# Two-layer graph network with residual layer norms: streamed adjacency tiles in three sweeps, with a planned order of products, tile slots and PSUM banks

A Trainium2 kernel in raw Bass, reviewed for correctness before it was run.

## The reference

~~~python
import numpy as np
import jax
import jax.numpy as jnp
def _softmax(x, axis=-1):
    return jax.nn.softmax(x, axis=axis)
def _gelu(x):
    return jax.nn.gelu(x, approximate=True)
def _silu(x):
    return jax.nn.silu(x)
def _sigmoid(x):
    return jax.nn.sigmoid(x)
def _layernorm(x, axis=-1, eps=1e-05):
    m = jnp.mean(x, axis=axis, keepdims=True)
    v = jnp.var(x, axis=axis, keepdims=True)
    return (x - m) / jnp.sqrt(v + eps)
def _scatter_add(tgt, idx, src, axis=0):
    return tgt.at[idx].add(src)
def _segment_sum(src, seg, n):
    return jax.ops.segment_sum(src, seg, n)
kernel_name = 'mk_adj_resnorm_d2_adj_r2_c3e8ef'
def setup_inputs(seed: int=0):
    np.random.seed(seed)
    _w = jnp.asarray
    def _rec_inputs():
        import jax
        import jax.numpy as jnp
        _gk = jax.random.key(seed)
        x = -0.000929 + 1 * jax.random.normal(jax.random.fold_in(_gk, 1), (8192, 128), jnp.float32)
        _a = jax.random.bernoulli(jax.random.fold_in(_gk, 2), 0.000244141, (8192, 8192))
        _a = jnp.logical_or(_a, jnp.swapaxes(_a, -1, -2))
        _a = jnp.logical_or(_a, jnp.eye(8192, dtype=bool))
        _af = _a.astype(jnp.float32)
        _af = _af * jax.random.uniform(jax.random.fold_in(_gk, 3), (8192, 8192), jnp.float32, 0.05, 1)
        adj = _af
        return (x, adj)
    x, adj = _rec_inputs()
    def _L0_gnn_setup():
        import jax, jax.numpy as jnp
        import numpy as np
        OVERFLOW_MARGIN = 1e-08
        N, D, OUT = (4096, 128, 128)
        key = jax.random.key(seed)
        k1, k2, k3 = jax.random.split(key, 3)
        values = jax.random.normal(k1, (N, D), dtype=jnp.float32)
        adjacency = jax.random.uniform(k2, (N, N), dtype=jnp.float32)
        W = jax.random.normal(k3, (D, OUT), dtype=jnp.float32) * 0.05
        b = jnp.zeros((OUT,), dtype=jnp.float32)
        return {'values': values, 'adjacency': adjacency, 'W': W, 'b': b}
    _L0_gnn_all = _L0_gnn_setup()
    _L0_gnn_in = {k: v for k, v in _L0_gnn_all.items() if k in ('W', 'b')}
    del _L0_gnn_all
    def _L1_gnn_setup():
        import jax, jax.numpy as jnp
        import numpy as np
        N = 8192
        C = 128
        F = 128
        key = jax.random.key(seed)
        k1, k2, k3, k4 = jax.random.split(key, 4)
        X = jax.random.normal(k1, (N, C), dtype=jnp.float32)
        adj = jax.random.uniform(k2, (N, N), dtype=jnp.float32)
        W = jax.random.normal(k3, (C, F), dtype=jnp.float32) * 0.05
        b = jax.random.normal(k4, (F,), dtype=jnp.float32) * 0.05
        return {'X': X, 'adj': adj, 'W': W, 'b': b}
    _L1_gnn_all = _L1_gnn_setup()
    _L1_gnn_in = {k: v for k, v in _L1_gnn_all.items() if k in ('W', 'b')}
    del _L1_gnn_all
    return {'x': x, 'adj': adj, 'L0_gnn_W': _L0_gnn_in['W'], 'L0_gnn_b': _L0_gnn_in['b'], 'L1_gnn_W': _L1_gnn_in['W'], 'L1_gnn_b': _L1_gnn_in['b']}
def reference(x, adj, L0_gnn_W, L0_gnn_b, L1_gnn_W, L1_gnn_b):
    import jax
    import jax.numpy as jnp
    def _L0_gnn_ref(values, adjacency, W, b):
        import jax, jax.numpy as jnp
        import numpy as np
        OVERFLOW_MARGIN = 1e-08
        N, D, OUT = (4096, 128, 128)
        fc_sc = values @ W + b
        d = jnp.sum(adjacency, axis=1)
        d_inv_sqrt = 1.0 / (jnp.sqrt(d) + OVERFLOW_MARGIN)
        laplacian = adjacency * d_inv_sqrt[:, None] * d_inv_sqrt[None, :]
        return laplacian @ fc_sc
    def _L1_gnn_ref(X, adj, W, b):
        import jax, jax.numpy as jnp
        import numpy as np
        N = 8192
        C = 128
        F = 128
        adj_hat = adj + jnp.eye(adj.shape[0], dtype=adj.dtype)
        d_inv_sqrt = 1.0 / jnp.sqrt(jnp.sum(adj_hat, axis=1))
        adj_norm = adj_hat * d_inv_sqrt[:, None] * d_inv_sqrt[None, :]
        out = adj_norm @ (X @ W) + b
        return jax.nn.relu(out)
    x = _layernorm(x + _L0_gnn_ref(x, adj, L0_gnn_W, L0_gnn_b), axis=-1)
    x = _layernorm(x + _L1_gnn_ref(x, adj, L1_gnn_W, L1_gnn_b), axis=-1)
    return x
_drawn_inputs = setup_inputs
def setup_inputs(seed=0):
    import zlib
    import numpy as np
    out = dict(_drawn_inputs(seed))
    spreads = {'L0_gnn_b': (0.0, 0.1)}
    factors = {}
    for name, (base, spread) in spreads.items():
        noise = np.random.default_rng([zlib.crc32(name.encode()), seed]).standard_normal(out[name].shape)
        drawn = base * np.exp(spread * noise) if base else spread * noise
        out[name] = jnp.asarray(drawn.astype(out[name].dtype))
    for name, factor in factors.items():
        out[name] = (out[name] * factor).astype(out[name].dtype)
    return out
~~~

## The kernel

A first version; none has passed the check yet.

The kernel reads the adjacency matrix in 512 by 512 tiles. A first sweep gathers row sums and already does every layer 0 product whose features are known, keeping tiles near the diagonal until their column is scaled. A second sweep finishes layer 0 from the last row upward and does the right half of layer 1 from the same tiles, and a third sweep does the left half. Python functions plan the step order, assign each load to one of 14 tile slots (four lent from `feat1` during sweep 1) and assign accumulation groups to six PSUM banks. The engines are then ordered by counted semaphores.

~~~python
from contextlib import ExitStack
import concourse.bass as bass
from concourse import mybir
P = 128
N = 8192
T = 512
Q = T // P
NB = N // T
TILE = Q * T
NEAR = 3
OWN_SLOTS = 10
LENT_SLOTS = 4
BANKS = 6
DEFER = 2
ALU = mybir.AluOpType
ACT = mybir.ActivationFunctionType
AX = mybir.AxisListType
F32 = mybir.dt.float32
def plan():
    loads = [(1, i, j) for i in range(NB) for j in range(NB)]
    loads += [(2, i, j) for i in reversed(range(NB - 1)) for j in reversed(range(i + 1, NB))]
    loads += [(3, i, j) for i in reversed(range(NB)) for j in reversed(range(i + 1))]
    number = {key: n for n, key in enumerate(loads)}
    steps = []
    def product(layer, sweep, i, j):
        steps.append(("product", layer, number[(sweep, i, j)], i, j))
    def scaled(i):
        for k in range(min(NEAR, i) + 1):
            product(0, 1, i - k, i)
    for i in range(NB):
        for j in range(i):
            if j == min(DEFER, i - 1):
                scaled(i - 1)
            product(0, 1, i, j)
        steps += [("features0", i), ("degree", i)]
    scaled(NB - 1)
    for sweep, i, j in loads[NB * NB:]:
        if sweep == 2 and j > i + NEAR:
            product(0, sweep, i, j)
        product(1, sweep, i, j)
    last0 = {}
    last1 = {}
    count = 0
    for s in steps:
        if s[0] == "product":
            (last0 if s[1] == 0 else last1)[s[3]] = count
            if s[1] == 1:
                last1.setdefault(("need", s[4]), count)
            count += 1
    before = {}
    turn0 = -1
    for i in reversed(range(NB)):
        need = last1[("need", i)]
        turn0 = min(max(last0[i] + 2, turn0 + 2), need)
        before.setdefault(turn0, []).append(("turn0", i))
        before.setdefault(min(turn0 + 2, need), []).append(("turn1", i))
        before.setdefault(min(turn0 + 3, need), []).append(("features1", i))
    for i in range(NB):
        before.setdefault(last1[i] + 2, []).append(("turn_out", i))
    out = []
    count = 0
    for s in steps:
        if s[0] == "product":
            out += before.pop(count, [])
            count += 1
        out.append(s)
    for at in sorted(before):
        out += before[at]
    return loads, out
def place(loads, steps):
    last_step = [-1] * len(loads)
    free_at = list(range(len(loads)))
    newest = 0
    unit = 0
    for s in steps:
        if s[0] == "product":
            newest = max(newest, s[2])
            free_at[s[2]] = newest
            last_step[s[2]] = unit
            unit += 1
    slots = OWN_SLOTS + LENT_SLOTS
    holds = [None] * slots
    slot_of, before = [], []
    for n, (sweep, _, _) in enumerate(loads):
        usable = range(slots if sweep == 1 else OWN_SLOTS)
        s = min(usable, key=lambda s: (-1 if holds[s] is None else free_at[holds[s]], s))
        assert holds[s] is None or free_at[holds[s]] < n
        slot_of.append(s)
        before.append(holds[s])
        holds[s] = n
    return slot_of, before, last_step
def groups(steps):
    first, last, kind_of = {}, {}, []
    unit = 0
    for s in steps:
        if s[0] == "product":
            _, layer, load, i, j = s
            g = (("early0" if j <= i + NEAR else "late0") if layer == 0 else ("right1" if j > i else "left1"), i)
            first.setdefault(g, unit)
            last[g] = unit
            kind_of.append(g)
            unit += 1
    bank, turn = {}, {}
    ends = [-1] * BANKS
    used = [0] * BANKS
    for g in sorted(first, key=lambda g: first[g]):
        b = min(range(BANKS), key=lambda b: ends[b])
        assert ends[b] < first[g]
        bank[g], turn[g] = b, used[b]
        ends[b] = last[g]
        used[b] += 1
    return kind_of, first, last, bank, turn
def gnn_kernel(
    nc: bass.Bass,
    x_rows: bass.AP,
    x_cols: bass.AP,
    adj_tiles: bass.AP,
    w0: bass.AP,
    b0: bass.AP,
    w1: bass.AP,
    b1: bass.AP,
    out: bass.AP,
    x1_rows: bass.AP,
):
    loads, steps = plan()
    slot_of, held_before, last_product = place(loads, steps)
    group_of, first, last, bank_of, bank_turn = groups(steps)
    SLOTS = OWN_SLOTS + LENT_SLOTS
    with ExitStack() as ctx:
        def sb(name, shape):
            return ctx.enter_context(nc.sbuf_tensor(name, shape, F32))
        def sem(name):
            return ctx.enter_context(nc.semaphore(name))
        sums_t = sb("sums_t", [P, NB, T])
        feat0 = sb("feat0", [P, NB * Q, P])
        feat1 = sb("feat1", [P, NB * Q, P])
        own = sb("own", [P, OWN_SLOTS, TILE])
        lent = feat1[:, :, :].rearrange("p (s a) f -> p s (a f)", s=LENT_SLOTS)
        scratch = sb("scratch", [P, 8 * T])
        run = scratch[:, 0:TILE]
        rowsum = scratch[:, 4 * T:5 * T]
        x_t = scratch[:, 5 * T:7 * T].rearrange("p (r n) -> p r n", r=2)
        biased = scratch[:, 7 * T:8 * T].rearrange("p (q f) -> p q f", q=Q)
        y_t = scratch[:, 0:2 * T].rearrange("p (r n) -> p r n", r=2)
        z = scratch[:, 2 * T:3 * T].rearrange("p (q f) -> p q f", q=Q)
        x1_back = scratch[:, 3 * T:5 * T].rearrange("p (r q f) -> p r q f", r=2, q=Q)
        o = scratch[:, 5 * T:7 * T].rearrange("p (r q f) -> p r q f", r=2, q=Q)
        x_in = sb("x_in", [P, 2, Q, P])
        h = sb("h", [P, Q, P])
        x1 = sb("x1", [P, Q, P])
        x1_t = sb("x1_t", [P, T])
        w0_sb = sb("w0_sb", [P, P])
        w1_sb = sb("w1_sb", [P, P])
        b0_sb = sb("b0_sb", [P, P])
        b1_sb = sb("b1_sb", [P, P])
        ident = sb("ident", [P, P])
        ones = sb("ones", [P, 1])
        scale = sb("scale", [P, NB, 2, Q])
        deg = sb("deg", [P, 2, Q])
        root = sb("root", [P, 2, Q])
        inv = sb("inv", [P, 2, Q])
        margin = sb("margin", [P, 2, Q])
        stats = sb("stats", [P, Q, 6])
        moments = sb("moments", [P, Q, 2])
        var = sb("var", [P, Q])
        sdev = sb("sdev", [P, Q])
        rstd = sb("rstd", [P, Q])
        def tile(n, q):
            s = slot_of[n]
            return (own[:, s, q * T:(q + 1) * T] if s < OWN_SLOTS
                    else lent[:, s - OWN_SLOTS, q * T:(q + 1) * T])
        def whole(n):
            s = slot_of[n]
            return own[:, s, :] if s < OWN_SLOTS else lent[:, s - OWN_SLOTS, :]
        acc = [ctx.enter_context(nc.psum_tensor(f"acc{b}", [P, T], F32)) for b in range(BANKS)]
        turned = ctx.enter_context(nc.psum_tensor("turned", [P, T], F32))
        mixed = ctx.enter_context(nc.psum_tensor("mixed", [P, T], F32))
        turned_q = turned[:, :].rearrange("p (q f) -> p q f", q=Q)
        mixed_q = mixed[:, :].rearrange("p (q f) -> p q f", q=Q)
        tile_landed = [sem(f"tile_landed{s}") for s in range(SLOTS)]
        bank_emptied = [sem(f"bank_emptied{b}") for b in range(BANKS)]
        const_landed = sem("const_landed")
        x_t_landed = [sem(f"x_t_landed{r}") for r in range(2)]
        x_landed = [sem(f"x_landed{r}") for r in range(2)]
        x1_back_landed = [sem(f"x1_back_landed{r}") for r in range(2)]
        zeroed = sem("zeroed")
        ident_ready = sem("ident_ready")
        consts_ready = sem("consts_ready")
        products_done = sem("products_done")
        tile_summed = sem("tile_summed")
        row_folded = sem("row_folded")
        mixed0_done = sem("mixed0_done")
        mixed0_used = sem("mixed0_used")
        degree_done = sem("degree_done")
        deg_ready = sem("deg_ready")
        root_ready = sem("root_ready")
        scale_ready = sem("scale_ready")
        feat0_ready = sem("feat0_ready")
        sums0_ready = sem("sums0_ready")
        late_sums0_ready = sem("late_sums0_ready")
        sums1_ready = sem("sums1_ready")
        turn0_done = sem("turn0_done")
        h_ready = sem("h_ready")
        var_ready = sem("var_ready")
        sdev_ready = sem("sdev_ready")
        x1_ready = sem("x1_ready")
        turn1_done = sem("turn1_done")
        x1_t_ready = sem("x1_t_ready")
        mixed1_done = sem("mixed1_done")
        feat1_ready = sem("feat1_ready")
        x1_stored = sem("x1_stored")
        y_t_ready = sem("y_t_ready")
        turn_out_done = sem("turn_out_done")
        z_ready = sem("z_ready")
        out_ready = sem("out_ready")
        out_stored = [sem(f"out_stored{r}") for r in range(2)]
        dve_step = sem("dve_step")
        def nth_up(i):
            return NB - 1 - i
        landings = []
        seen = [0] * SLOTS
        for n in range(len(loads)):
            seen[slot_of[n]] += 1
            landings.append(seen[slot_of[n]])
        norms = [(s[0], s[1]) for s in steps if s[0] in ("turn0", "turn_out")]
        norm_at = {key: n for n, key in enumerate(norms)}
        block = ctx.enter_context(nc.Block())
        @block.sync
        def _(sp):
            for dst, src in ((w0_sb[:, :], w0), (w1_sb[:, :], w1),
                             (b0_sb[:, :], b0.partition_broadcast(P)), (b1_sb[:, :], b1.partition_broadcast(P))):
                sp.dma_start(dst, src).then_inc(const_landed, 16)
            for n, (sweep, i, j) in enumerate(loads):
                if sweep == 1 and j == 0:
                    if i >= 2:
                        sp.wait_ge(mixed0_done, i - 1)
                    sp.dma_start(x_t[:, i % 2, :], x_cols[:, i * T:(i + 1) * T]).then_inc(x_t_landed[i % 2], 16)
                m = held_before[n]
                if m is not None:
                    if loads[m][0] == 1:
                        sp.wait_ge(tile_summed, m + 1)
                    if last_product[m] >= 0:
                        sp.wait_ge(products_done, last_product[m] + 1)
                sp.dma_start(whole(n), adj_tiles[i, j]).then_inc(tile_landed[slot_of[n]], 16)
        @block.gpsimd
        def _(pool):
            nc.gpsimd.memset(ident[:, :], 0.0).then_inc(zeroed, 1)
            pool.wait_ge(zeroed, 1)
            nc.gpsimd.affine_select(out=ident[:, :], in_=ident[:, :], compare_op=ALU.not_equal, fill=1.0,
                                    base=0, pattern=[[-1, P]], channel_multiplier=1).then_inc(ident_ready, 1)
            def load_x(i):
                r = nth_up(i) % 2
                pool.dma_start(x_in[:, r], x_rows[i]).then_inc(x_landed[r], 16)
            def load_x1(i):
                r = nth_up(i) % 2
                pool.dma_start(x1_back[:, r], x1_rows[i]).then_inc(x1_back_landed[r], 16)
            load_x(NB - 1)
            load_x(NB - 2)
            for i in reversed(range(NB)):
                pool.wait_ge(x1_ready, nth_up(i) + 1)
                pool.dma_start(x1_rows[i], x1[:, :, :]).then_inc(x1_stored, 16)
                if i >= 2:
                    load_x(i - 2)
            pool.wait_ge(x1_stored, 16 * NB)
            load_x1(NB - 1)
            load_x1(NB - 2)
            for i in reversed(range(NB)):
                r = nth_up(i) % 2
                pool.wait_ge(out_ready, nth_up(i) + 1)
                pool.dma_start(out[i], o[:, r]).then_inc(out_stored[r], 16)
                if i >= 2:
                    load_x1(i - 2)
            for r in range(2):
                pool.wait_ge(out_stored[r], 16 * (NB // 2))
        @block.tensor
        def _(pe):
            unit = 0
            for s in steps:
                kind, i = s[0], s[1]
                if kind == "product":
                    _, layer, n, i, j = s
                    g = group_of[unit]
                    if unit == first[g] and bank_turn[g] > 0:
                        pe.wait_ge(bank_emptied[bank_of[g]], bank_turn[g])
                    pe.wait_ge(tile_landed[slot_of[n]], 16 * landings[n])
                    if layer == 0:
                        pe.wait_ge(feat0_ready, j + 1)
                    else:
                        pe.wait_ge(feat1_ready, nth_up(j) + 1)
                    feat = feat0 if layer == 0 else feat1
                    for q in range(Q):
                        mm = nc.tensor.matmul(acc[bank_of[g]][:, :], feat[:, j * Q + q, :], tile(n, q),
                                              start=(unit == first[g] and q == 0),
                                              stop=(unit == last[g] and q == Q - 1))
                    mm.then_inc(products_done, 1)
                    unit += 1
                elif kind == "features0":
                    if i == 0:
                        pe.wait_ge(const_landed, 64)
                    else:
                        pe.wait_ge(mixed0_used, i)
                    pe.wait_ge(x_t_landed[i % 2], 16 * (i // 2 + 1))
                    for q in range(Q):
                        mm = nc.tensor.matmul(mixed_q[:, q, :], x_t[:, i % 2, q * P:(q + 1) * P], w0_sb[:, :],
                                              start=True, stop=True)
                    mm.then_inc(mixed0_done, 1)
                elif kind == "degree":
                    if i == 0:
                        pe.wait_ge(consts_ready, 1)
                    pe.wait_ge(row_folded, i + 1)
                    for q in range(Q):
                        mm = nc.tensor.matmul(turned[:, q:q + 1], rowsum[:, q * P:(q + 1) * P], ones[:, :],
                                              start=True, stop=True)
                    mm.then_inc(degree_done, 1)
                elif kind == "turn0":
                    if i == NB - 1:
                        pe.wait_ge(ident_ready, 1)
                        pe.wait_ge(deg_ready, NB)
                    else:
                        pe.wait_ge(h_ready, nth_up(i))
                    if i < NB - 1 - NEAR:
                        pe.wait_ge(late_sums0_ready, NB - 1 - NEAR - i)
                    else:
                        pe.wait_ge(sums0_ready, i + 1)
                    for q in range(Q):
                        mm = nc.tensor.transpose(turned_q[:, q, :], sums_t[:, i, q * P:(q + 1) * P], ident[:, :])
                    mm.then_inc(turn0_done, 1)
                elif kind == "turn1":
                    if i == NB - 1:
                        pe.wait_ge(mixed0_used, NB)
                    else:
                        pe.wait_ge(feat1_ready, nth_up(i))
                    pe.wait_ge(x1_ready, nth_up(i) + 1)
                    for q in range(Q):
                        mm = nc.tensor.transpose(mixed_q[:, q, :], x1[:, q, :], ident[:, :])
                    mm.then_inc(turn1_done, 1)
                elif kind == "features1":
                    pe.wait_ge(x1_t_ready, nth_up(i) + 1)
                    for q in range(Q):
                        mm = nc.tensor.matmul(mixed_q[:, q, :], x1_t[:, q * P:(q + 1) * P], w1_sb[:, :],
                                              start=True, stop=True)
                    mm.then_inc(mixed1_done, 1)
                elif kind == "turn_out":
                    if i == NB - 1:
                        pe.wait_ge(h_ready, NB)
                    else:
                        pe.wait_ge(z_ready, nth_up(i))
                    pe.wait_ge(y_t_ready, nth_up(i) + 1)
                    for q in range(Q):
                        mm = nc.tensor.transpose(turned_q[:, q, :], y_t[:, nth_up(i) % 2, q * P:(q + 1) * P],
                                                 ident[:, :])
                    mm.then_inc(turn_out_done, 1)
        @block.scalar
        def _(act):
            def root_of_variance(key):
                act.wait_ge(var_ready, norm_at[key] + 1)
                nc.scalar.activation(sdev[:, :], var[:, :], ACT.Sqrt).then_inc(sdev_ready, 1)
            unit = 0
            for s in steps:
                kind, i = s[0], s[1]
                if kind == "degree":
                    act.wait_ge(deg_ready, i + 1)
                    nc.scalar.activation(root[:, :, :], deg[:, :, :], ACT.Sqrt).then_inc(root_ready, 1)
                    act.wait_ge(scale_ready, i + 1)
                    act.wait_ge(mixed0_used, i + 1)
                    for q in range(Q):
                        ins = nc.scalar.activation(feat0[:, i * Q + q, :], biased[:, q, :], ACT.Copy,
                                                   scale=scale[:, i, 0, q:q + 1])
                    ins.then_inc(feat0_ready, 1)
                elif kind == "product":
                    g = group_of[unit]
                    if unit == last[g] and g[0] in ("early0", "right1"):
                        act.wait_ge(products_done, unit + 1)
                        nc.scalar.copy(sums_t[:, g[1], :], acc[bank_of[g]][:, :]).then_inc(bank_emptied[bank_of[g]], 1)
                        act.wait_ge(bank_emptied[bank_of[g]], bank_turn[g] + 1)
                        act.sem_inc(sums0_ready if g[0] == "early0" else sums1_ready, 1)
                    unit += 1
                elif kind == "turn0":
                    root_of_variance((kind, i))
                elif kind == "turn1":
                    act.wait_ge(turn1_done, nth_up(i) + 1)
                    nc.scalar.copy(x1_t[:, :], mixed[:, :]).then_inc(x1_t_ready, 1)
                elif kind == "features1":
                    act.wait_ge(mixed1_done, nth_up(i) + 1)
                    for q in range(Q):
                        ins = nc.scalar.activation(feat1[:, i * Q + q, :], mixed_q[:, q, :], ACT.Copy,
                                                   scale=scale[:, i, 1, q:q + 1])
                    ins.then_inc(feat1_ready, 1)
                elif kind == "turn_out":
                    root_of_variance((kind, i))
        @block.vector
        def _(dve):
            taken = [0]
            def then(ins):
                taken[0] += 1
                ins.then_inc(dve_step, 1)
                dve.wait_ge(dve_step, taken[0])
            nc.vector.memset(margin[:, 1, :], 0.0)
            nc.vector.memset(margin[:, 0, :], 1e-8)
            nc.vector.memset(ones[:, :], 1.0).then_inc(consts_ready, 1)
            dve.wait_ge(consts_ready, 1)
            def refine(dst, square, guess):
                then(nc.vector.tensor_scalar(guess, guess, 1e-30, None, ALU.max))
                then(nc.vector.reciprocal(dst, guess))
                then(nc.vector.tensor_tensor(dst, dst, square, ALU.mult))
                then(nc.vector.tensor_tensor(dst, dst, guess, ALU.add))
            def take_degree(i):
                dve.wait_ge(degree_done, i + 1)
                if i > 0:
                    dve.wait_ge(root_ready, i)
                nc.vector.tensor_copy(deg[:, 0, :], turned[:, 0:Q])
                nc.vector.tensor_scalar(deg[:, 1, :], turned[:, 0:Q], 1.0, None, ALU.add).then_inc(deg_ready, 1)
            def make_scale(i):
                dve.wait_ge(mixed0_done, i + 1)
                if i > 0:
                    dve.wait_ge(feat0_ready, i)
                for q in range(Q):
                    ins = nc.vector.tensor_tensor(biased[:, q, :], mixed_q[:, q, :], b0_sb[:, :], ALU.add)
                ins.then_inc(mixed0_used, 1)
                dve.wait_ge(root_ready, i + 1)
                refine(inv[:, :, :], deg[:, :, :], root[:, :, :])
                then(nc.vector.scalar_tensor_tensor(out=inv[:, :, :], in0=inv[:, :, :], scalar=0.5,
                                                    in1=margin[:, :, :], op0=ALU.mult, op1=ALU.add))
                nc.vector.reciprocal(scale[:, i, :, :], inv[:, :, :]).then_inc(scale_ready, 1)
            def normalise(key, dst, done):
                for q in range(Q):
                    ins = nc.vector.bn_stats(stats[:, q, :], h[:, q, :])
                then(ins)
                for q in range(Q):
                    ins = nc.vector.bn_aggr(moments[:, q, :], stats[:, q, :])
                then(ins)
                nc.vector.tensor_scalar(var[:, :], moments[:, :, 1], 1e-5, None, ALU.add).then_inc(var_ready, 1)
                dve.wait_ge(sdev_ready, norm_at[key] + 1)
                refine(rstd[:, :], var[:, :], sdev[:, :])
                then(nc.vector.tensor_scalar(rstd[:, :], rstd[:, :], 0.5, None, ALU.mult))
                then(nc.vector.reciprocal(rstd[:, :], rstd[:, :]))
                for q in range(Q):
                    ins = nc.vector.tensor_scalar(dst[:, q, :], h[:, q, :], moments[:, q, 0:1], rstd[:, q:q + 1],
                                                  ALU.subtract, ALU.mult)
                ins.then_inc(done, 1)
            for n in range(NB * NB):
                i, j = n // NB, n % NB
                dve.wait_ge(tile_landed[slot_of[n]], 16 * landings[n])
                if j == 0:
                    ins = nc.vector.tensor_copy(run, whole(n))
                else:
                    dve.wait_ge(tile_summed, n)
                    ins = nc.vector.tensor_tensor(run, run, whole(n), ALU.add)
                ins.then_inc(tile_summed, 1)
                if i > 0 and j == 0:
                    take_degree(i - 1)
                if i > 0 and j == 1:
                    make_scale(i - 1)
                if j == NB - 1:
                    dve.wait_ge(tile_summed, n + 1)
                    if i > 0:
                        dve.wait_ge(degree_done, i)
                    nc.vector.tensor_reduce(rowsum, run.rearrange("p (q n) -> p n q", q=Q), AX.X,
                                            ALU.add).then_inc(row_folded, 1)
            take_degree(NB - 1)
            make_scale(NB - 1)
            unit = 0
            for s in steps:
                kind, i = s[0], s[1]
                if kind == "product":
                    g = group_of[unit]
                    if unit == last[g] and g[0] == "late0":
                        dve.wait_ge(products_done, unit + 1)
                        dve.wait_ge(sums0_ready, g[1] + 1)
                        nc.vector.tensor_tensor(sums_t[:, g[1], :], sums_t[:, g[1], :], acc[bank_of[g]][:, :],
                                                ALU.add).then_inc(bank_emptied[bank_of[g]], 1)
                        dve.wait_ge(bank_emptied[bank_of[g]], bank_turn[g] + 1)
                        dve.sem_inc(late_sums0_ready, 1)
                    if unit == last[g] and g[0] == "left1":
                        r = nth_up(g[1]) % 2
                        dve.wait_ge(products_done, unit + 1)
                        if nth_up(g[1]) >= 2:
                            dve.wait_ge(turn_out_done, nth_up(g[1]) - 1)
                        if g[1] == NB - 1:
                            ins = nc.vector.tensor_copy(y_t[:, r, :], acc[bank_of[g]][:, :])
                        else:
                            dve.wait_ge(sums1_ready, nth_up(g[1]))
                            ins = nc.vector.tensor_tensor(y_t[:, r, :], acc[bank_of[g]][:, :], sums_t[:, g[1], :],
                                                          ALU.add)
                        ins.then_inc(bank_emptied[bank_of[g]], 1)
                        dve.wait_ge(bank_emptied[bank_of[g]], bank_turn[g] + 1)
                        dve.sem_inc(y_t_ready, 1)
                    unit += 1
                elif kind == "turn0":
                    dve.wait_ge(turn0_done, nth_up(i) + 1)
                    dve.wait_ge(x_landed[nth_up(i) % 2], 16 * (nth_up(i) // 2 + 1))
                    for q in range(Q):
                        ins = nc.vector.scalar_tensor_tensor(
                            out=h[:, q, :], in0=turned_q[:, q, :], scalar=scale[:, i, 0, q:q + 1],
                            in1=x_in[:, nth_up(i) % 2, q, :], op0=ALU.mult, op1=ALU.add)
                    ins.then_inc(h_ready, 1)
                    dve.wait_ge(h_ready, nth_up(i) + 1)
                    if i < NB - 1:
                        dve.wait_ge(turn1_done, nth_up(i))
                        dve.wait_ge(x1_stored, 16 * nth_up(i))
                    normalise((kind, i), x1, x1_ready)
                elif kind == "turn_out":
                    r = nth_up(i) % 2
                    dve.wait_ge(turn_out_done, nth_up(i) + 1)
                    dve.wait_ge(feat1_ready, nth_up(i) + 1)
                    nc.vector.tensor_tensor(z, turned_q[:, :, :], feat1[:, i * Q:(i + 1) * Q, :],
                                            ALU.add).then_inc(z_ready, 1)
                    dve.wait_ge(z_ready, nth_up(i) + 1)
                    for q in range(Q):
                        ins = nc.vector.scalar_tensor_tensor(
                            out=z[:, q, :], in0=z[:, q, :], scalar=scale[:, i, 1, q:q + 1],
                            in1=b1_sb[:, :], op0=ALU.mult, op1=ALU.add)
                    then(ins)
                    dve.wait_ge(x1_back_landed[r], 16 * (nth_up(i) // 2 + 1))
                    then(nc.vector.scalar_tensor_tensor(out=h[:, :, :], in0=z, scalar=0.0,
                                                        in1=x1_back[:, r], op0=ALU.max, op1=ALU.add))
                    if nth_up(i) >= 2:
                        dve.wait_ge(out_stored[r], 16 * (nth_up(i) // 2))
                    normalise((kind, i), o[:, r], out_ready)
def kernel(x, adj, L0_gnn_W, L0_gnn_b, L1_gnn_W, L1_gnn_b):
    import numpy as _np
    import concourse.bacc as _bacc
    from concourse.bass_utils import run_bass_kernel_spmd as _run
    arrays = {
        "x_rows": _np.ascontiguousarray(_np.asarray(x).reshape(NB, Q, P, P).transpose(0, 2, 1, 3)),
        "x_cols": _np.ascontiguousarray(_np.asarray(x).T),
        "adj_tiles": _np.ascontiguousarray(
            _np.asarray(adj).reshape(NB, T, NB, Q, P).transpose(0, 2, 4, 3, 1)).reshape(NB, NB, P, TILE),
        "w0": _np.ascontiguousarray(L0_gnn_W),
        "b0": _np.ascontiguousarray(L0_gnn_b),
        "w1": _np.ascontiguousarray(L1_gnn_W),
        "b1": _np.ascontiguousarray(L1_gnn_b),
    }
    nc = _bacc.Bacc("TRN2", target_bir_lowering=False, num_devices=1)
    args = [nc.dram_tensor(name, a.shape, F32, kind="ExternalInput").ap() for name, a in arrays.items()]
    args.append(nc.dram_tensor("out_rows", (NB, P, Q, P), F32, kind="ExternalOutput").ap())
    args.append(nc.dram_tensor("x1_rows", (NB, P, Q, P), F32, kind="Internal").ap())
    gnn_kernel(nc, *args)
    r = _run(nc, [arrays], core_ids=[0])
    got = r.results[0]["out_rows"]
    return _np.ascontiguousarray(got.transpose(0, 2, 1, 3)).reshape(N, P)
~~~

## The check

The check is the build for the chip, then a run in the instruction-level simulator with its race detector on. The run must end, and the outputs must be finite and agree with the reference within bounds. The ways it can end:

A. it passes
B. a data race: two accesses to the same memory (SBUF, PSUM or DRAM) that nothing orders, a PSUM bank conflict among them
C. a semaphore race: a wait that different increments can meet, or an increment or clear that is not ordered with a wait and can change what the wait sees
D. deadlock or hang: instructions wait on each other for ever, whether the build finds the cycle, the simulator stops, or the run times out
E. NaN or inf turns up in an output or on the way
F. wrong values: finite, but they differ from the reference by more than the check allows
G. a read of memory that was never written or still holds another tile's data, or an access out of bounds
H. the build refuses the kernel: no space, an operand or instruction that the hardware rules do not allow, or a check of the builder such as low-precision accumulation
I. the chip stops the program with an error

## The review, before the run

**Tile slots in sweep 1 (least trusted).**
`place` calls a slot reusable once load `newest` has landed. It builds `newest` only from the loads of products: `newest = max(newest, s[2])`. The `degree` steps do not enter it, although every product on column j also waits for `feat0_ready >= j + 1`. That needs the degree of row j, hence all 16 loads of that row.

For most columns `DEFER` covers this. `scaled(i)` for i >= 2 comes after product (i+1, 1), so `free_at` is 16(i+1)+1, past the end of row i. `scaled(1)` follows (2, 0), giving 32, which is also enough. For `scaled(15)`, tile (15,15) itself gives 255.

Column 0 differs. In row 1, `min(DEFER, i - 1)` is 0, so `scaled(0)` precedes every other product. Product (0,0) is unit 0 with load 0, so `free_at[0] = 0`.

Slot choice with numbers:
- Loads 0 to 13 take slots 0 to 13.
- At load 14, the held loads 0 to 4 have `free_at` 0, 32, 49, 65 and 4, and loads 5 to 13 have their own numbers.
- The minimum is slot 0, and the assert `free_at[holds[s]] < n` reads 0 < 14 and holds.
- So `held_before[14] = 0` and `last_product[0] = 0`.

At run time:
- SP, before load 14, executes `sp.wait_ge(products_done, last_product[m] + 1)`, that is `products_done >= 1`.
- PE passes features0 of row 0, then stops at `pe.wait_ge(row_folded, i + 1)` in degree 0, ahead of unit 0 in its stream. Unit 0 would also need `feat0_ready >= 1`.
- DVE adds tiles 0 to 13, then waits for `tile_landed[0] >= 32`, which is load 14. `row_folded` comes only after n = 15.
- ACT waits for `deg_ready >= 1`, and Pool for `x1_ready >= 1`.

SP waits on PE, PE on DVE, and DVE on SP. No other engine raises any of these counts, so the ring is closed. Each queue is in order, and no later instruction can break it.

**Could something fail earlier?**
- SBUF: about 210,250 bytes per partition, against roughly 208 KiB (212,992) usable according to the Trainium skill's page "SBUF — State Buffer". It fits.
- PSUM: six `acc` tensors plus `turned` and `mixed` make eight 2 KiB banks.
- Semaphores: under the 256 on the core, of which some are reserved.
- `groups`: a new `early0` group opens while at most four others are open, and sweep 2 keeps two open. Six banks suffice and the assert holds.
- `place`: at most about ten near tiles are pinned out of 14 slots in sweep 1. All own slots are free by load 256, so its assert never fires.
- Races before the stall: `run` is ordered by `tile_summed`, loads by one semaphore per slot, and constants by `const_landed >= 64`. The first 14 tiles go to fresh slots. Nothing unordered was found.

**Later parts, checked in case the start is passed.**
- `scratch` reuse: `y_t` and `z` follow `run` on DVE, behind its wait for the last `degree_done`, which PE raises after its own wait for `row_folded` >= 16. `x1_back` is loaded after `x1_stored` reaches 256, and `o` follows the last `mixed0_done`.
- `feat1` over lent slots: its first write follows turn0 of row 15, which waits for all 16 `sums0_ready`. All sweep 1 products are then done.
- `sums_t` reuse by `right1`: each turn0 precedes the closing right product in step order (178, 180, 182 and 186 against 178, 180, 183 and 188). ACT also waits for `var_ready` there.
- `sums0_ready` arrives in row order up to 11, then 15, 14, 13, 12. Turn0 of row 15 waits for 16, so the counts agree.
- Tile layout and transposed output match `adj @ feat`. The self term, margin, ReLU and both norms match the reference. The square root is refined by one Newton step.

Chances: A 1%, B 2%, C 1%, D 91%, E 0.5%, F 1%, G 0.5%, H 2.5%, I 0.5%.
Forecast: D

## The result

The version deadlocked.

~~~text
DeadlockException: Deadlock detected!
simulate(): machine quiescent with 22 timeline(s) still parked — deadlock:
  core 0 I-1280: parked on SemWait { wait: SyncWait { sync_type: semaphore, id: 147, ant_name: Some("x1_ready"), wait_mode: sem_ge_imm, wait_value: Some(1), wait_reg: None }, receive_overhead_ns: 8 }
  core 0 I-1386: parked on DeviceAcquire { device: Engine { engine: PE, component: WAIT_STAGE }, role: OTHER, parts: DeviceParts { mask: 65535, mode: 0 } }
  core 0 I-1386: parked on SemWait { wait: SyncWait { sync_type: semaphore, id: 132, ant_name: Some("row_folded"), wait_mode: sem_ge_imm, wait_value: Some(1), wait_reg: None }, receive_overhead_ns: 29 }
  core 0 I-1387: parked on DeviceAcquire { device: Engine { engine: PE, component: WAIT_STAGE }, role: OTHER, parts: DeviceParts { mask: 65535, mode: 0 } }
  core 0 I-1388: parked on DeviceAcquire { device: Engine { engine: PE, component: WAIT_STAGE }, role: OTHER, parts: DeviceParts { mask: 65535, mode: 0 } }
  core 0 I-1389: parked on DeviceAcquire { device: Engine { engine: PE, component: WAIT_STAGE }, role: OTHER, parts: DeviceParts { mask: 65535, mode: 0 } }
  core 0 I-1391: parked on DeviceAcquire { device: Engine { engine: PE, component: WAIT_STAGE }, role: OTHER, parts: DeviceParts { mask: 65535, mode: 0 } }
  core 0 I-5052: parked on SemWait { wait: SyncWait { sync_type: semaphore, id: 136, ant_name: Some("deg_ready"), wait_mode: sem_ge_imm, wait_value: Some(1), wait_reg: None }, receive_overhead_ns: 8 }
  core 0 I-5054: parked on DeviceAcquire { device: Engine { engine: Activation, component: WAIT_STAGE }, role: OTHER, parts: DeviceParts { mask: 65535, mode: 0 } }
  core 0 I-5527: parked on SemWait { wait: SyncWait { sync_type: semaphore, id: 100, ant_name: Some("tile_landed0"), wait_mode: sem_ge_imm, wait_value: Some(32), wait_reg: None }, receive_overhead_ns: 11 }
  core 0 I-73: parked on SemWait { wait: SyncWait { sync_type: semaphore, id: 130, ant_name: Some("products_done"), wait_mode: sem_ge_imm, wait_value: Some(1), wait_reg: None }, receive_overhead_ns: 0 }
  Core 0: PE waits for DVE, DVE waits for SP, SP waits for PE.
  Core 0: PE is stuck at I-1386 (Matmult, kernel.py:312): row_folded (Sem132) is 0 and must be >= 1. DVE I-5533 (TensorReduce, kernel.py:458) would add 1, but comes 4 instructions after I-5527, where DVE is stuck; 15 more instructions would add to it.
[cut]
~~~

## The repair

A later version passed the same check. Against the failing version:

~~~diff
--- before.py
+++ after.py
@@ -75,6 +75,8 @@
     for s in steps:
         if s[0] == "product":
             newest = max(newest, s[2])
+            if s[1] == 0 and s[4] < NB - 1:
+                newest = max(newest, NB * (s[4] + 1) + 1)
             free_at[s[2]] = newest
             last_step[s[2]] = unit
             unit += 1
@@ -217,6 +219,7 @@
         dve_step = sem("dve_step")
         def nth_up(i):
             return NB - 1 - i
+        sums0_rows = [g[1] for g in sorted(last, key=lambda g: last[g]) if g[0] == "early0"]
         landings = []
         seen = [0] * SLOTS
         for n in range(len(loads)):
@@ -321,7 +324,7 @@
                     if i < NB - 1 - NEAR:
                         pe.wait_ge(late_sums0_ready, NB - 1 - NEAR - i)
                     else:
-                        pe.wait_ge(sums0_ready, i + 1)
+                        pe.wait_ge(sums0_ready, sums0_rows.index(i) + 1)
                     for q in range(Q):
                         mm = nc.tensor.transpose(turned_q[:, q, :], sums_t[:, i, q * P:(q + 1) * P], ident[:, :])
                     mm.then_inc(turn0_done, 1)
@@ -408,6 +411,7 @@
                 dve.wait_ge(degree_done, i + 1)
                 if i > 0:
                     dve.wait_ge(root_ready, i)
+                    dve.wait_ge(scale_ready, i)
                 nc.vector.tensor_copy(deg[:, 0, :], turned[:, 0:Q])
                 nc.vector.tensor_scalar(deg[:, 1, :], turned[:, 0:Q], 1.0, None, ALU.add).then_inc(deg_ready, 1)
             def make_scale(i):
@@ -422,6 +426,9 @@
                 then(nc.vector.scalar_tensor_tensor(out=inv[:, :, :], in0=inv[:, :, :], scalar=0.5,
                                                     in1=margin[:, :, :], op0=ALU.mult, op1=ALU.add))
                 nc.vector.reciprocal(scale[:, i, :, :], inv[:, :, :]).then_inc(scale_ready, 1)
+            def h_normalised(n):
+                kind, i = norms[n]
+                dve.wait_ge(x1_ready if kind == "turn0" else out_ready, nth_up(i) + 1)
             def normalise(key, dst, done):
                 for q in range(Q):
                     ins = nc.vector.bn_stats(stats[:, q, :], h[:, q, :])
@@ -442,6 +449,8 @@
                 i, j = n // NB, n % NB
                 dve.wait_ge(tile_landed[slot_of[n]], 16 * landings[n])
                 if j == 0:
+                    if i > 0:
+                        dve.wait_ge(row_folded, i)
                     ins = nc.vector.tensor_copy(run, whole(n))
                 else:
                     dve.wait_ge(tile_summed, n)
@@ -466,7 +475,7 @@
                     g = group_of[unit]
                     if unit == last[g] and g[0] == "late0":
                         dve.wait_ge(products_done, unit + 1)
-                        dve.wait_ge(sums0_ready, g[1] + 1)
+                        dve.wait_ge(sums0_ready, sums0_rows.index(g[1]) + 1)
                         nc.vector.tensor_tensor(sums_t[:, g[1], :], sums_t[:, g[1], :], acc[bank_of[g]][:, :],
                                                 ALU.add).then_inc(bank_emptied[bank_of[g]], 1)
                         dve.wait_ge(bank_emptied[bank_of[g]], bank_turn[g] + 1)
@@ -489,6 +498,8 @@
                 elif kind == "turn0":
                     dve.wait_ge(turn0_done, nth_up(i) + 1)
                     dve.wait_ge(x_landed[nth_up(i) % 2], 16 * (nth_up(i) // 2 + 1))
+                    if norm_at[(kind, i)] > 0:
+                        h_normalised(norm_at[(kind, i)] - 1)
                     for q in range(Q):
                         ins = nc.vector.scalar_tensor_tensor(
                             out=h[:, q, :], in0=turned_q[:, q, :], scalar=scale[:, i, 0, q:q + 1],
@@ -512,6 +523,7 @@
                             in1=b1_sb[:, :], op0=ALU.mult, op1=ALU.add)
                     then(ins)
                     dve.wait_ge(x1_back_landed[r], 16 * (nth_up(i) // 2 + 1))
+                    h_normalised(norm_at[(kind, i)] - 1)
                     then(nc.vector.scalar_tensor_tensor(out=h[:, :, :], in0=z, scalar=0.0,
                                                         in1=x1_back[:, r], op0=ALU.max, op1=ALU.add))
                     if nth_up(i) >= 2:
~~~

## Which parts matter

Each of these was run through the same check:

- the repair without its part at lines 411 to 411 (from `nc.vector.tensor_copy(deg[:, 0, :], turned[:, 0:Q])`) of the failing version: passed the check
- the repair without its part at lines 469 to 469 (from `dve.wait_ge(sums0_ready, g[1] + 1)`) of the failing version: passed the check
- the repair without its part at lines 492 to 515 (from `for q in range(Q):`) of the failing version: passed the check
- only the part of the repair at lines 78 to 78 (from `free_at[s[2]] = newest`) of the failing version: failed with a data race ("RaceCondition: Single-core race (core 0) / WRITE(scratch) without proper synchronization with prior op READ(scratch) which is DVE instruction #20, but this WRITE is only synchronized with DVE instructions through #19. / Prior Instruction I-5533 : DVE TensorReduce wait:S[tile_summed]>=16 out=[dt.float32@scratch_set+2048:[[4096, 128], [1, 512]]] in=[dt.float32@scratch_set:[[4096, 128], [1, 512], [512, 4]]] op=AluOpType.add axis=AxisListType.X  update:S[row_folded]++1")
- only the part of the repair at lines 220 to 324 (from `landings = []`) of the failing version: deadlocked, as before
- only the part of the repair at lines 411 to 411 (from `nc.vector.tensor_copy(deg[:, 0, :], turned[:, 0:Q])`) of the failing version: deadlocked, as before

## Why

**Fault.** `place` decides when a slot may be reloaded. It takes `newest` only from the loads of products (`newest = max(newest, s[2])`). A layer 0 product on column j also waits for `feat0_ready >= j + 1`. That value comes through the row sum of row j and then `take_degree` and `make_scale`, which DVE issues, for rows 0 to 14, after the first and second tiles of the next row. So for j up to 14 the product really needs load 16(j+1)+1.

**Slot arithmetic.** In row 1, `min(DEFER, i - 1)` is 0, so product (0,0) is unit 0 on load 0 and `free_at[0]` stays 0. Loads 0 to 13 fill 14 slots. Load 14 then picks slot 0, and the assert sees 0 < 14.

**Code order, then the ring.**
- SP: the wait for unit 0 stands just before the DMA of load 14.
- DVE: the add of load 14 stands before the `tensor_reduce` that raises `row_folded`.
- PE: the degree step of row 0, with its wait on `row_folded`, stands before unit 0.

SP parks on `products_done` >= 1, DVE on `tile_landed0` >= 32 (the second landing in slot 0), and PE on `row_folded` >= 1. The tool prints these three values and "PE waits for DVE, DVE waits for SP, SP waits for PE." ACT on `deg_ready` and Pool on `x1_ready` merely follow.

**What removes it.** The addition at line 78, `newest = max(newest, NB * (s[4] + 1) + 1)`, makes `free_at[0]` 17. Load 14 then takes the slot of load 4, which has no product in sweep 1. This is a cure, because the slot plan now respects the dependency. With that part alone the run gets past this ring and fails with a data race instead.

**The race behind it.** The prior operation is I-5533, the `tensor_reduce` reading `run`, called DVE instruction #20. Three memsets and sixteen accumulation steps come before it, so it is the first row's reduce. The next write to `run` is `nc.vector.tensor_copy(run, whole(n))` of row 1. The wait on `tile_summed` covers instructions up to #19 only. The added `dve.wait_ge(row_folded, i)` orders the two. That part was neither run alone nor left out.

**A second deadlock, by count (not run).** Sweep 1 has 178 layer 0 products. Units 174 to 177 close the early groups of rows 15, 14, 13 and 12. `turn0` of row 15 is placed before unit 176, yet waits for `sums0_ready` >= 16. Increments 15 and 16 come only after units 176 and 177, which stand later in the PE stream. `sums0_rows.index(i) + 1` makes this wait 13. That part alone deadlocked as before, because the first ring comes earlier.

**Parts not needed for the check.** The repair passed with each of these left out on its own: the added wait at 411, the change at 469, and the `h_normalised` waits at 492 to 515. Leaving out all three together was not run. The change at 469 alters no value: rows 0 to 11 close in order, so `index` equals the row. The helper `h_normalised` does nothing without its calls.

**Not settled.** No run leaves out the part at 78, the part at 220 to 324 or the `row_folded` wait. That these three together suffice is not run.

## On a chip

A chip would hang too: the Trainium skill's "Trainium Architecture — The Big Picture" gives each engine its own instruction stream, synchronised only through semaphores. The code's waits close a ring over three of those streams, which does not depend on timing. No chip run is shown.

## The review in hindsight

The forecast and cause were right. The deciding step was to see that `degree` steps do not enter `newest`, then to work out `free_at[0] = 0` and slot 0 for load 14. The three parked waits match the tool's values.

Some statements were weaker. "Turn0 of row 15 waits for 16, so the counts agree" compared totals without placing the step. The listed positions start at row 14; row 15's is before unit 176, while the last two increments need units 176 and 177.

"hence all 16 loads of that row" is right for the degree, but for rows 0 to 14 `feat0_ready` needs two loads more, since `make_scale(i - 1)` is issued at `j == 1` of the next row. Column 1 therefore needs 33, and "giving 32, which is also enough" is wrong. By count load 33 takes slot 4, so this does no harm here (not run).

"`run` is ordered by `tile_summed`" holds for the adds before the stall, but the section on later parts never asked what orders the row's `tensor_reduce` against the next row's `tensor_copy`. The only wait there is on the tile's landing.

## What to carry to other kernels

When Python code plans buffer reuse, list everything the releasing instruction waits for, through every engine, and compare the latest load it needs with the load that reuses the slot. An assert in the planner proves only what the planner models. For a counting semaphore, find which instructions of the waiter's own stream each increment depends on, since the right total can still be out of reach at that point. A deadlock can hide later faults: here, lifting it uncovered a race on `run`.
